# A change to a kernel

A Trainium2 kernel in Tile. Each change is traced through the code before it is run; then its result is given, and at the end why.

## The inputs

The reference program's inputs, by name, type and shape:

~~~text
x: float32 [16, 1024, 256]
adj: int32 [1024, 1024]
L0_gnn_mlp1_w: float32 [256, 512]
L0_gnn_mlp1_b: float32 [512]
L0_gnn_mlp2_w: float32 [512, 256]
L0_gnn_mlp2_b: float32 [256]
L0_gnn_W_fc: float32 [512, 512]
L0_gnn_a_fc: float32 [1024, 1]
L0_gnn_W_hand: float32 [256, 256]
L0_gnn_a_hand: float32 [512, 1]
L1_gnn_W: float32 [256, 256]
L1_gnn_a: float32 [512, 1]
~~~

## The kernel

This version passes the check below. Parts that the changes do not touch are left out, as marked.

~~~python
from contextlib import ExitStack
import concourse.bass as bass
import concourse.tile as tile
from concourse import mybir
from concourse._compat import with_exitstack
from concourse.masks import make_identity
F32 = mybir.dt.float32
BF16 = mybir.dt.bfloat16
I32 = mybir.dt.int32
U8 = mybir.dt.uint8
AF = mybir.ActivationFunctionType
OP = mybir.AluOpType
AX = mybir.AxisListType
PSUM = bass.MemoryType.PSUM
P = 128
HALF = 512
BIG = 1.0e30
EPS = 1e-5
SLOPE_A = 0.2
# ... lines 20 to 25 left out
def fast_path(ctx: ExitStack, tc: tile.TileContext, alarm, x, adj, w1, b1, w2, b2, w_fc, a_fc,
              w_hand, a_hand, w_l1, a_l1, out):
    nc = tc.nc
    NB, N, F = x.shape
    H = w1.shape[1]
    NT = N // P
    FC = F // P
    HC = H // P
    NH = N // HALF
    TH = HALF // P
    R = H + 2
    K = H + 1
    const = ctx.enter_context(tc.tile_pool(name="const", bufs=1))
    big = ctx.enter_context(tc.tile_pool(name="big", bufs=1))
    work = ctx.enter_context(tc.tile_pool(name="work", bufs=2))
    small = ctx.enter_context(tc.tile_pool(name="small", bufs=3))
    psum = ctx.enter_context(tc.tile_pool(name="psum", bufs=1, space=PSUM))
    dram = ctx.enter_context(tc.tile_pool(name="dram", bufs=1, space=bass.MemoryType.DRAM))
    def mm_psum(name):
        return psum.tile([P, HALF], F32, tag="mm", name=name, bufs=4)
    def tr_psum(name):
        return psum.tile([P, HALF], F32, tag="tr", name=name, bufs=2)
    def bc_psum(name):
        return psum.tile([P, NH * HALF], F32, tag="bc", name=name, bufs=1)
# ... lines 50 to 64 left out
    nc.gpsimd.affine_select(out=upto, in_=upto, pattern=[[1, P]], compare_op=OP.is_ge, fill=0.0,
                            base=0, channel_multiplier=-1)
    after = const.tile([P, P], F32, name="after")
# ... lines 68 to 76 left out
    def attention_weight(src, vec, kc, fo, parts, name):
        per = fo // parts
        extra = 2 // parts
        lo = 0 if parts == 2 else extra
# ... lines 81 to 89 left out
    def weight_columns(t, a_bc, kc, fo, parts):
        per = fo // parts
        lo = 0 if parts == 2 else 2
# ... lines 93 to 106 left out
    wfc_sb, wfc_columns = attention_weight(w_fc, a_fc, HC, H, 2, "wfc_sb")
    adj_sb = []
    for lo, n, tag, bufs in ((0, 4, "resT", 2), (4, 2, "onat", 1), (6, 2, "x", 3)):
        if tag == "x":
            x_second = load_x(1, "xn")
        a_t = big.tile([P, n, N], I32, tag=tag, name=f"adj_{lo}", bufs=bufs)
# ... lines 113 to 116 left out
    wh_sb, wh_columns = attention_weight(w_hand, a_hand, FC, F, 1, "wh_sb")
    wl_sb, wl_columns = attention_weight(w_l1, a_l1, FC, F, 1, "wl_sb")
# ... lines 119 to 121 left out
    def less_columns():
# ... lines 123 to 128 left out
    sorted_d = [nc.dram_tensor(f"sorted{k}", [N, R], F32, kind="Internal").ap() for k in range(2)]
    fine_d = [dram.tile([N + 1, 2 * K], F32, name=f"fine{k}") for k in range(2)]
    coarse_d = [dram.tile([P + 1, 2 * K], F32, name=f"coarse{k}") for k in range(2)]
    zero = work.tile([1, K], F32, tag="carry", name="zero", bufs=2)
# ... lines 133 to 141 left out
    def build_masks(t):
        a_t = adj_sb[t]
        valid = work.tile([P, N], BF16, tag="part", name=f"valid_{t}")
        count = small.tile([P, 1], F32, tag="count", name=f"count_{t}")
        nc.vector.tensor_scalar(valid, a_t, 0.0, None, op0=OP.is_gt, op1=OP.add, accum_out=count)
        junk = work.tile([P, N], U8, tag="junk", name=f"low_{t}", bufs=1)
        nc.scalar.activation(junk, a_t, AF.Relu, scale=-1.0, accum_out=wrong[:, 0, t:t + 1])
        nc.vector.tensor_scalar(wrong[:, 1, t:t + 1], count, 0.5, None, op0=OP.is_lt)
        nc.vector.tensor_scalar(valid, valid, wrong[:, 1, t:t + 1], None, op0=OP.max)
        pt = psum.tile([P, NT, P], BF16, tag="tr", name=f"mask_ps_{t}", bufs=2)
# ... lines 152 to 156 left out
    PAIR = 2 * P
    NQ = N // PAIR
    ATT = 8
    def at(lo, hi, steps):
        for i, step in enumerate(steps):
            table.append((lo + (hi - lo) * i / len(steps), len(table), step))
# ... lines 163 to 166 left out
    def cols(t2d, first=0, n=None):
        n = t2d.shape[1] if n is None else n
        return [t2d[:, first + u:first + u + 1] for u in range(n)]
    def row_broadcast(dst, col):
        for u in range(len(col)):
            nc.tensor.transpose(dst[:, u * P:(u + 1) * P], col[u].to_broadcast([P, P]), ident)
    class Norm:
# ... lines 174 to 193 left out
        def turn(self, t):
            h, u = divmod(t, TH)
            if self.hT is None:
                self.hT = big.tile([P, FC, N], F32, tag="hT", name=f"hT{self.name}", bufs=2)
# ... lines 198 to 206 left out
        def stats_steps(self, h):
            return [partial(self.stats, t) for t in tiles(h)] + [partial(self.root, h)]
        def turn_at(self, t0, h, ahead=2.5):
            at(t0 - ahead, t0 - ahead + 1.6, [partial(self.center, t) for t in tiles(h)])
            at(t0, t0 + 0.1, [partial(self.turn, t) for t in tiles(h)])
# ... lines 212 to 215 left out
    class Masked:
# ... lines 217 to 222 left out
        def project(self, t):
# ... lines 224 to 229 left out
            hT = self.get_hT()
# ... lines 231 to 234 left out
        def extremes(self):
            f2 = self.hm[:, :, 1]
            self.ext = small.tile([P, 2], F32, tag="ext", name=f"ext{self.name}")
            nc.vector.tensor_reduce(self.ext[:, 0:1], f2, AX.X, OP.max)
            nc.vector.tensor_reduce(self.ext[:, 1:2], f2, AX.X, OP.min)
        def vectors(self):
            slope = self.slope
            f1, f2 = self.hm[:, :, 0], self.hm[:, :, 1]
            ext_ps = tr_psum(f"extps{self.name}")
            row_broadcast(ext_ps[:, :2 * P], cols(self.ext))
            top = small.tile([P, 4], F32, tag="top", name=f"top{self.name}")
            nc.vector.tensor_reduce(top[:, 0:1], ext_ps[:, :P], AX.X, OP.max)
            nc.vector.tensor_reduce(top[:, 1:2], ext_ps[:, P:2 * P], AX.X, OP.min)
            g = small.tile([P, NT], F32, tag="g", name=f"g{self.name}")
            nc.vector.tensor_scalar(g, f1, top[:, 0:1], 0.0, op0=OP.add, op1=OP.max)
            nc.vector.tensor_scalar(top[:, 2:3], top[:, 0:1], slope - 1.0, None, op0=OP.mult)
            nc.vector.tensor_scalar(top[:, 3:4], top[:, 0:1], -slope, None, op0=OP.mult)
            nc.vector.scalar_tensor_tensor(trouble[:, 1:2], top[:, 0:1], top[:, 1:2],
                                           trouble[:, 1:2], op0=OP.subtract, op1=OP.max)
            self.qwd = qwd = small.tile([P, 3, NT], F32, tag="qwd", name=f"qwd{self.name}")
            nc.scalar.activation(qwd[:, 0, :], g, AF.Exp, scale=slope - 1.0)
            nc.scalar.activation(qwd[:, 1, :], f2, AF.Exp, bias=top[:, 2:3], scale=1.0 - slope)
            nc.scalar.activation(qwd[:, 2, :], f2, AF.Exp, bias=top[:, 3:4], scale=slope)
            nc.vector.tensor_scalar_max(qwd[:, 1, :], qwd[:, 1, :], W_MIN)
            nc.vector.tensor_scalar_max(qwd[:, 2, :], qwd[:, 2, :], D_MIN)
        def row(self):
            rows_ps = bc_psum(f"rowsps{self.name}")
            row_broadcast(rows_ps, cols(self.qwd[:, 0, :]))
            self.rows = work.tile([P, N], F32, tag="rows", name=f"rows{self.name}")
            nc.scalar.copy(self.rows, rows_ps)
        def scale(self, j):
            h = self.hm[:, j, 2:2 + F + self.ONES]
            nc.scalar.activation(h, h, AF.Copy, scale=self.qwd[:, 2, j:j + 1])
        def weight(self, q, j):
            a_t = big.tile([P, PAIR], F32, tag="att", name=f"att{self.name}_{q}_{j}", bufs=ATT)
            nc.vector.scalar_tensor_tensor(a_t, self.rows[:, q * PAIR:(q + 1) * PAIR],
                                           self.qwd[:, 1, j:j + 1],
                                           edge[:, j, q * PAIR:(q + 1) * PAIR], op0=OP.max,
                                           op1=OP.mult)
            self.att[q, j] = a_t
        def product(self, q, j):
            for t in (2 * q, 2 * q + 1):
                if j == 0:
                    self.out[t] = mm_psum(f"o{self.name}_{t}")
                nc.tensor.matmul(self.out[t][:, :F + self.ONES],
                                 lhsT=self.att[q, j][:, (t % 2) * P:(t % 2 + 1) * P],
                                 rhs=self.hm[:, j, 2:2 + F + self.ONES], start=(j == 0),
                                 stop=(j == NT - 1))
    class Gnn0(Masked):
        ONES = 2
        def finish(self, t):
            ps, name = self.out[t], f"{self.name}_{t}"
            rec = small.tile([P, 2], F32, tag="rec2", name=f"rec{name}")
            nc.vector.reciprocal(rec, ps[:, F:F + 2])
            e = work.tile([P, F], F32, tag="e2", name=f"e{name}", bufs=3)
            pos = work.tile([P, F], F32, tag="e1", name=f"pos{name}")
            nc.scalar.activation(e, ps[:, :F], AF.Relu, scale=rec[:, 1:2])
            nc.scalar.activation(pos, ps[:, :F], AF.Relu, scale=rec[:, 0:1])
            self.out[t] = e, pos
        def combine(self, t, o_nat):
            e, pos = self.out[t]
            nc.scalar.activation(e, e, AF.Exp, scale=-1.0)
            nc.scalar.activation(e, e, AF.Exp, bias=neg1)
# ... lines 298 to 300 left out
        def update(self, t, xt):
            nc.vector.scalar_tensor_tensor(xt[:, t, :], self.out[t], 0.0, xt[:, t, :], op0=OP.max,
                                           op1=OP.add)
    class Gnn1(Masked):
        def finish(self, t):
            ps = self.out[t]
            rec = small.tile([P, 1], F32, tag="rec1", name=f"rec{self.name}_{t}")
            nc.vector.reciprocal(rec, ps[:, F:F + 1])
            r = work.tile([P, F], F32, tag="e1", name=f"r{self.name}_{t}")
            nc.scalar.activation(r, ps[:, :F], AF.Relu, scale=rec)
# ... lines 311 to 313 left out
        def store(self, h, xt, b):
            nc.sync.dma_start(out[b, h * HALF:(h + 1) * HALF, :].rearrange("(t p) f -> p t f", p=P),
                              xt[:, h * TH:(h + 1) * TH, :])
    class Dense:
        def __init__(self, b):
            self.b = b
            self.resT = self.h_nat = self.oT = self.o_nat = None
            self.hps = {}
            self.writers, self.readers = [], []
            self.parts = {}
            self.got = {}
            self.dens = {}
        def mlp1(self, h, c, hT):
            if self.resT is None:
                self.resT = big.tile([P, HC, N], F32, tag="resT", name=f"resT_{self.b}", bufs=2)
            ps = mm_psum(f"m1_{self.b}_{h}_{c}")
            for kc in range(FC):
                nc.tensor.matmul(ps, lhsT=w1_sb[:, kc, c * P:(c + 1) * P],
                                 rhs=hT[:, kc, h * HALF:(h + 1) * HALF],
                                 start=(kc == 0), stop=(kc == FC - 1))
            nc.scalar.activation(self.resT[:, c, h * HALF:(h + 1) * HALF], ps, AF.Relu,
                                 bias=b1_sb[:, c:c + 1])
        def project(self, t, g):
            if self.h_nat is None:
                self.h_nat = big.tile([P, NT, 2, F + 1], F32, tag="seq", name=f"hnat_{self.b}",
                                      bufs=2)
                self.fs = small.tile([P, 2, NT], F32, tag="fs", name=f"fs_{self.b}")
            ps = mm_psum(f"h_{self.b}_{t}_{g}")
            for kc in range(HC):
                nc.tensor.matmul(ps[:, :F + 1], lhsT=self.resT[:, kc, t * P:(t + 1) * P],
                                 rhs=wfc_sb[:, kc, g, :], start=(kc == 0), stop=(kc == HC - 1))
            nc.scalar.copy(self.h_nat[:, t, g, :], ps[:, :F + 1])
            if g == 0:
                nc.gpsimd.tensor_copy(self.fs[:, 0, t:t + 1], self.h_nat[:, t, 0, F:])
                nc.gpsimd.memset(self.h_nat[:, t, 0, F:], 1.0)
        def columns(self):
            nc.vector.tensor_copy(self.fs[:, 1, :], self.h_nat[:, :, 1, F])
            self.ext = small.tile([P, 1], F32, tag="extd", name=f"extd_{self.b}")
            nc.vector.tensor_reduce(self.ext, self.fs[:, 1, :], AX.X, OP.max)
        def row(self):
            b, ext = self.b, self.ext
            r2_ps = bc_psum(f"r2ps_{b}")
            row_broadcast(r2_ps, cols(self.fs[:, 1, :]))
            self.r2 = work.tile([P, N], F32, tag="rows", name=f"r2_{b}")
            nc.scalar.copy(self.r2, r2_ps)
            ext_ps = tr_psum(f"extdps_{b}")
            row_broadcast(ext_ps[:, :P], [ext])
            self.top = small.tile([P, 3], F32, tag="topd", name=f"topd_{b}")
            nc.vector.tensor_reduce(self.top[:, 0:1], ext_ps[:, :P], AX.X, OP.max)
            nc.vector.tensor_scalar(self.top[:, 1:2], self.top[:, 0:1], -1.0, None, op0=OP.mult)
            nc.vector.tensor_scalar(self.top[:, 2:3], self.top[:, 0:1], -SLOPE_A, None,
                                    op0=OP.mult)
# ... lines 366 to 368 left out
        def rank(self, t):
            r2, rank = self.r2, self.ranks
            s = self.fs[:, 1, t:t + 1]
            junk = work.tile([P, N], U8, tag="junk", name=f"junk_{self.b}_{t}", bufs=1)
            if t:
                nc.vector.tensor_scalar(junk[:, :t * P], r2[:, :t * P], s, None, op0=OP.is_le,
                                        op1=OP.add, accum_out=rank[:, 0, t:t + 1])
            nc.vector.tensor_scalar(junk[:, t * P:], r2[:, t * P:], s, None, op0=OP.is_lt,
                                    op1=OP.add, accum_out=rank[:, 1, t:t + 1])
            nc.vector.scalar_tensor_tensor(junk[:, t * P:(t + 1) * P], r2[:, t * P:(t + 1) * P], s,
                                           after, op0=OP.is_equal, op1=OP.mult,
                                           accum_out=rank[:, 2, t:t + 1])
            nc.vector.scalar_tensor_tensor(self.place[:, t:t + 1], rank[:, 0, t:t + 1],
                                           rank[:, 1, t:t + 1], rank[:, 2, t:t + 1], op0=OP.add,
                                           op1=OP.add)
        def scatter(self, t):
            made = nc.gpsimd.indirect_dma_start(
                out=sorted_d[self.b % 2],
                out_offset=bass.IndirectOffsetOnAxis(ap=self.place[:, t:t + 1], axis=0),
                in_=self.h_nat[:, t].rearrange("p g f -> p (g f)"), in_offset=None)
            if self.b >= 2:
                for reader in dense[self.b - 2].readers:
                    wait_for(made, reader, "the buffer is read")
            for other in self.writers:
                tc.declare_no_dep(made.ins, other.ins, query=mybir.DependencyQuery.ANY_SYNC,
                                  reason="distinct rows")
            self.writers.append(made)
        def query(self):
            f1 = self.fs[:, 0, :]
            self.q = small.tile([P, NT], F32, tag="qd", name=f"qd_{self.b}")
            nc.vector.tensor_scalar(self.q, f1, self.top[:, 0:1], 0.0, op0=OP.add, op1=OP.max)
            nc.scalar.activation(self.q, self.q, AF.Exp, scale=SLOPE_A - 1.0)
            self.signs = small.tile([P, NT], F32, tag="signs", name=f"signs_{self.b}")
        def sign(self, t):
            junk = work.tile([P, N], mybir.dt.int8, tag="junk2", name=f"junk2_{self.b}_{t}",
                             bufs=1)
            nc.scalar.activation(junk, self.r2, AF.Sign, bias=self.fs[:, 0, t:t + 1],
                                 accum_out=self.signs[:, t:t + 1])
        def count(self):
            self.k = k = small.tile([P, 2, NT], I32, tag="k", name=f"k_{self.b}")
            nc.vector.tensor_scalar(k[:, 0, :], self.signs, -0.5, N / 2, op0=OP.mult, op1=OP.add)
            nc.vector.tensor_scalar(k[:, 1, :], k[:, 0, :], 3, None, op0=OP.arith_shift_right)
        def read_sorted(self):
            self.xs = big.tile([P, NT, R], F32, tag="seq", name=f"xs_{self.b}", bufs=2)
            rows = sorted_d[self.b % 2].rearrange("(p r) f -> p r f", p=P)
            for h in range(2):
                reader = nc.sync.dma_start(self.xs[:, half(h)], rows[:, half(h)])
                for made in self.writers:
                    wait_for(reader, made, "rows of the buffer")
                self.readers.append(reader)
        def sums_begin(self):
            b = self.b
            self.bd = small.tile([P, 2, NT], F32, tag="bd", name=f"bd_{b}")
            self.tt = big.tile([P, NT, K], F32, tag="seq", name=f"tt_{b}", bufs=2)
            self.all_t = work.tile([P, K], F32, tag="part", name=f"all_{b}")
            nc.gpsimd.memset(self.tt[:, 0, :], 0.0)
        def sums_weights(self, h):
            f2 = self.xs[:, half(h), K]
            nc.scalar.activation(self.bd[:, 1, half(h)], f2, AF.Exp, bias=self.top[:, 2:3],
                                 scale=SLOPE_A)
            nc.scalar.activation(self.bd[:, 0, half(h)], f2, AF.Exp, bias=self.top[:, 1:2],
                                 scale=1.0)
        def sum_before(self, r):
            xs, bd, tt = self.xs, self.bd, self.tt
            if r == 0:
                nc.vector.tensor_scalar(tt[:, 1, :], xs[:, 0, :K], bd[:, 1, 0:1], None, op0=OP.mult)
            else:
                nc.vector.scalar_tensor_tensor(tt[:, r + 1, :] if r + 1 < NT else self.all_t,
                                               xs[:, r, :K], bd[:, 1, r:r + 1], tt[:, r, :],
                                               op0=OP.mult, op1=OP.add)
        def write_before(self):
            nc.sync.dma_start(fine_d[self.b % 2][:N, :K].rearrange("(p r) f -> p r f", p=P),
                              self.tt)
        def sum_behind(self, r):
            xs, bd = self.xs, self.bd
            if r == NT - 1:
                nc.vector.tensor_scalar(xs[:, r, :K], xs[:, r, :K], bd[:, 0, r:r + 1], None,
                                        op0=OP.mult)
            else:
                nc.vector.scalar_tensor_tensor(xs[:, r, :K], xs[:, r, :K], bd[:, 0, r:r + 1],
                                               xs[:, r + 1, :K], op0=OP.mult, op1=OP.add)
        def write_behind(self):
            nc.sync.dma_start(fine_d[self.b % 2][:N, K:].rearrange("(p r) f -> p r f", p=P),
                              self.xs[:, :, :K])
        def carry(self, s):
            lhsT, total = ((upto, self.all_t), (after, self.xs[:, 0, :]))[s]
            carry = work.tile([P, K], F32, tag="carry", name=f"carry_{self.b}_{s}", bufs=2)
            for lo, n in ((0, F + 1), (F + 1, F)):
                ps = mm_psum(f"carry_{self.b}_{s}_{lo}")
                nc.tensor.matmul(ps[:, :n], lhsT=lhsT, rhs=total[:, lo:lo + n], start=True,
                                 stop=True)
                nc.scalar.copy(carry[:, lo:lo + n], ps[:, :n])
            coarse = coarse_d[self.b % 2]
            nc.sync.dma_start(coarse[:P, K:] if s else coarse[1:P + 1, :K], carry)
        def gather(self, h, coarse, u):
            if h not in self.got:
                self.got[h] = big.tile([P, TH, 2 * K], F32, tag="seq", name=f"got_{self.b}_{h}",
                                       bufs=2)
            t = h * TH + u
            nc.gpsimd.indirect_dma_start(
                out=self.got[h][:, u, :], out_offset=None,
                in_=(coarse_d if coarse else fine_d)[self.b % 2][:, :],
                in_offset=bass.IndirectOffsetOnAxis(ap=self.k[:, coarse, t:t + 1], axis=0),
                **({"compute_op": OP.add} if coarse else {}))
        def share(self, h):
            got = self.got[h]
            qh = self.q[:, h * TH:(h + 1) * TH]
            den = self.dens[h] = small.tile([P, 2, TH], F32, tag="den", name=f"den_{self.b}_{h}")
            nc.vector.tensor_mul(den[:, 0, :], got[:, :, F], qh)
            nc.vector.tensor_add(den[:, 0, :], den[:, 0, :], got[:, :, K + F])
            nc.vector.reciprocal(den[:, 0, :], den[:, 0, :])
            nc.vector.tensor_mul(den[:, 1, :], den[:, 0, :], qh)
        def mean(self, h, u):
            got, den, name = self.got[h], self.dens[h], f"{self.b}_{h}_{u}"
            part = work.tile([P, K], F32, tag="part", name=f"part_{name}")
            nc.scalar.activation(part, got[:, u, :K], AF.Copy, scale=den[:, 1, u:u + 1])
# ... lines 485 to 490 stand in the diff
            for u in range(TH):
                nc.tensor.transpose(ps[:, u * P:(u + 1) * P], self.hps[h, u][:, lo:lo + P], ident)
            e = work.tile([P, HALF], F32, tag="e2", name=f"e_{self.b}_{h}_{c}", bufs=3)
            nc.vector.tensor_scalar_min(e, ps, 0.0)
            nc.scalar.activation(e, e, AF.Exp)
            nc.scalar.activation(e, e, AF.Exp, bias=neg1)
            self.parts[h, c] = ps, e
        def merge_end(self, h, c):
            ps, e = self.parts.pop((h, c))
            dst = self.resT[:, c, h * HALF:(h + 1) * HALF]
            nc.vector.scalar_tensor_tensor(e, ps, 0.0, e, op0=OP.max, op1=OP.add)
            nc.gpsimd.tensor_add(dst, dst, e)
        def mlp2(self, h, c):
            if self.oT is None:
                self.oT = big.tile([P, FC, N], F32, tag="hT", name=f"oT_{self.b}", bufs=2)
            ps = mm_psum(f"m2_{self.b}_{h}_{c}")
            for kc in range(HC):
                nc.tensor.matmul(ps, lhsT=w2_sb[:, kc, c * P:(c + 1) * P],
                                 rhs=self.resT[:, kc, h * HALF:(h + 1) * HALF],
                                 start=(kc == 0), stop=(kc == HC - 1))
            nc.scalar.activation(self.oT[:, c, h * HALF:(h + 1) * HALF], ps, AF.Relu,
                                 bias=b2_less[:, c:c + 1])
        def natural(self, q):
            if self.o_nat is None:
                self.o_nat = big.tile([P, NT, F], F32, tag="onat", name=f"onat_{self.b}", bufs=1)
            ps = tr_psum(f"on_{self.b}_{q}")
            for u in range(2):
                for c in range(FC):
                    t = 2 * q + u
                    nc.tensor.transpose(ps[:, u * F + c * P:u * F + (c + 1) * P],
                                        self.oT[:, c, t * P:(t + 1) * P], ident)
            nc.scalar.activation(self.o_nat[:, 2 * q:2 * q + 2, :],
                                 ps.rearrange("p (u f) -> p u f", u=2), AF.Identity, bias=neg1)
    PERIOD = 142.0
    BETWEEN = (86.0, 88.3, 90.6, 92.9, 94.7, 96.4, 97.5, 99.5)
    xn = {0: x_first, 1: x_second}
    xs = {}
    norm1, norm2, dense, gnn0, gnn1 = {}, {}, {}, {}, {}
    def load_first(b):
        xn[b] = load_x(b, "xn")
    def load_again(b):
        xs[b] = load_x(b, "x")
    for b in range(NB):
        dense[b] = Dense(b)
        norm1[b] = Norm(lambda b=b: xn[b], b, 0)
        norm2[b] = Norm(lambda b=b: xs[b], b, 1)
        gnn0[b] = Gnn0(lambda b=b: dense[b].oT, wh_sb, SLOPE_A, b, "a")
        gnn1[b] = Gnn1(lambda b=b: norm2[b].hT, wl_sb, SLOPE_B, b, "b")
    def each(f, *ranges):
        out = [()]
        for r in ranges:
            out = [o + (i,) for o in out for i in r]
        return [partial(f, *o) for o in out]
    def first_norm(t0, b):
        n = norm1[b]
        at(t0 - 29.5, t0 - 28.5, n.stats_steps(0))
        at(t0 - 13, t0 - 9, n.stats_steps(1))
        n.turn_at(t0 - 22, 0, 4)
        n.turn_at(t0 + 0.2, 1, 4)
    def first_mlp(t0, b):
        d = dense[b]
        steps = [lambda h=h, c=c: d.mlp1(h, c, norm1[b].hT) for h in range(NH) for c in range(HC)]
        at(t0 + 0.7, t0 + 8, steps[:HC])
        at(t0 + 78.1, t0 + 85, steps[HC:])
    def dense_rows(t0, b):
        for t in range(NT):
            at(t0 + BETWEEN[t], t0 + BETWEEN[t], [partial(dense[b].project, t, 1)])
    def dense_begin(t0, b):
        d = dense[b]
        at(t0 - 38.5, t0 - 38.5, [d.columns])
        at(t0 - 31.5, t0 - 31.5, [d.row])
        at(t0 - 28, t0 - 12, each(d.rank, range(NT)))
        at(t0 - 33, t0 - 30.5, [partial(d.project, t, 0) for t in range(2)])
        at(t0 - 21, t0 - 8, [partial(d.project, t, 0) for t in range(2, NT)])
        scatter_steps.append(d.scatter)
        at(t0 - 18.5, t0 - 4.5, each(scatter_steps[-1], range(NT)))
        at(t0 - 6, t0 - 6, [d.query])
        at(t0 - 4, t0 - 4, [d.read_sorted])
    def dense_sums(t0, b):
        d = dense[b]
        at(t0 - 3, t0 - 3, [d.sums_begin])
        at(t0 + 8.5, t0 + 28, each(d.sign, range(NT)))
        for h in range(2):
            at(t0 + 6.5 + 4 * h, t0 + 6.5 + 4 * h, [partial(d.sums_weights, h)])
            at(t0 + 7.5 + 5 * h, t0 + 12.5 + 5 * h, each(d.sum_before, tiles(h)))
        at(t0 + 18, t0 + 18, [d.write_before])
# ... lines 577 to 595 stand in the diff
        at(t0 + 141.9, t0 + 141.9, [m.extremes])
    def weights(m, q, lo, hi):
        at(lo, hi, each(m.weight, [q], range(NT)))
    def masked_first(t0, b):
        m, n = gnn0[b], norm2[b]
        at(t0 + 1, t0 + 1, [m.vectors])
        at(t0 + 4, t0 + 4, [m.row])
        at(t0 + 4.5, t0 + 10, each(m.scale, range(NT)))
        weights(m, 0, t0 + 5.5, t0 + 10)
        at(t0 + 3, t0 + 3, [partial(load_again, b)])
        at(t0 + 4.5, t0 + 11, each(dense[b].natural, range(NT // 2)))
        at(t0 + 11, t0 + 39, each(m.product, range(NQ), range(NT)))
        for q in range(1, NQ):
            weights(m, q, t0 + 5.5 + 7 * q, t0 + 12 + 7 * q)
        for t in range(NT):
            lo = t0 + 18.2 + 7 * (t // 2) + 0.6 * (t % 2)
            at(lo, lo, [partial(m.finish, t)])
            at(lo + 1.2, lo + 1.2, [lambda t=t: m.combine(t, dense[b].o_nat)])
            at(lo + 5.2, lo + 5.2, [lambda t=t: m.update(t, xs[b])])
            at(lo + 9, lo + 9, [partial(n.stats, t)])
        for h in range(NH):
            at(t0 + 36 + 15 * h, t0 + 36 + 15 * h, [partial(n.root, h)])
    def second_norm(t0, b):
        n, m = norm2[b], gnn1[b]
        n.turn_at(t0 + 53.3, 0)
        n.turn_at(t0 + 67.3, 1)
        at(t0 + 71, t0 + 78, each(m.project, range(NT)))
        at(t0 + 78.5, t0 + 78.5, [m.extremes])
        at(t0 + 82, t0 + 82, [m.vectors])
        at(t0 + 113, t0 + 125, each(m.scale, range(NT)))
    def masked_second(t0, b):
        m = gnn1[b]
        at(t0 + 31.5, t0 + 31.5, [m.row])
        at(t0 + 39, t0 + 67, each(m.product, range(NQ), range(NT)))
        for q in range(NQ):
            weights(m, q, t0 + 33.5 + 7 * q, t0 + 38.9 + 7 * q)
        for t in range(NT):
            lo = t0 + 46.2 + 7 * (t // 2) + 0.6 * (t % 2)
            at(lo, lo, [partial(m.finish, t)])
            at(lo + 1.5, lo + 1.5, [lambda t=t: m.update(t, xs[b])])
        for h in range(NH):
# ... lines 637 to 662 stand in the diff
        base = b * PERIOD
        masked_first(base, b)
        second_norm(base, b)
        masked_second(base + PERIOD, b)
        if b + 1 < NB:
            dense_sums(base, b + 1)
            dense_end(base, b + 1)
        if b + 2 < NB:
            first_mlp(base, b + 2)
            dense_rows(base, b + 2)
            dense_begin(base + PERIOD, b + 2)
        if b + 3 < NB:
            at(base + 73, base + 73, [partial(load_first, b + 3)])
            first_norm(base + PERIOD, b + 3)
    scatters, last = [], None
    engine = mybir.EngineType
    with tc.manual_schedule(engines={engine.PE, engine.DVE, engine.Activation, engine.SP}):
        for _, _, step in sorted(table, key=lambda entry: entry[:2]):
            traced = nc.cur_bb.bb.instructions
            n = len(traced)
            step()
            is_scatter = getattr(step, "func", None) in scatter_steps
            for ins in traced[n:]:
                if ins.engine != engine.Pool:
                    continue
                before = [] if last is None else [last]
                if is_scatter:
                    scatters.append(ins)
                else:
                    before, scatters, last = before + scatters, [], ins
                for other in before:
                    tc.add_manual_dep(ins, other.name,
                                      mybir.DependencyInfo(mybir.DependencyClass.NoSync,
                                                           mybir.DependencyReason.DATA),
                                      reason="order of GpSimd")
    nc.vector.tensor_reduce(trouble[:, 0:1], wrong.rearrange("p s t -> p (s t)"), AX.X, OP.max)
    nc.vector.tensor_scalar(trouble[:, 0:1], trouble[:, 0:1], 0.0, None, op0=OP.is_gt)
    nc.vector.tensor_scalar(trouble[:, 1:2], trouble[:, 1:2], SPREAD, None, op0=OP.is_gt)
    nc.vector.tensor_max(trouble[:, 0:1], trouble[:, 0:1], trouble[:, 1:2])
    all_ps = tr_psum("all_ps")
    row_broadcast(all_ps[:, :P], [trouble[:, 0:1]])
    nc.vector.tensor_reduce(trouble[:, 1:2], all_ps[:, :P], AX.X, OP.max)
    nc.vector.tensor_copy(alarm, trouble[0:1, 1:2])
@with_exitstack
def general_path(ctx: ExitStack, tc: tile.TileContext, x, adj, w1, b1, w2, b2, w_fc, a_fc,
                  w_hand, a_hand, w_l1, a_l1, out):
    nc = tc.nc
    NB, N, F = x.shape
    H = w1.shape[1]
    NT = N // P
    FC = F // P
    HC = H // P
    NH = N // HALF
    TH = HALF // P
    const = ctx.enter_context(tc.tile_pool(name="const", bufs=1))
    big = ctx.enter_context(tc.tile_pool(name="big", bufs=1))
    work = ctx.enter_context(tc.tile_pool(name="work", bufs=2))
    small = ctx.enter_context(tc.tile_pool(name="small", bufs=3))
    psum = ctx.enter_context(tc.tile_pool(name="psum", bufs=1, space=PSUM))
    def mm_psum(name):
        return psum.tile([P, HALF], F32, tag="mm", name=name, bufs=4)
    def tr_psum(name):
        return psum.tile([P, HALF], F32, tag="tr", name=name, bufs=2)
    def bc_psum(name):
        return psum.tile([P, NH, HALF], F32, tag="bc", name=name, bufs=1)
    def load_x(b):
        xt = big.tile([P, NT, F], F32, tag="x", name=f"x_{b}", bufs=2)
# ... lines 730 to 744 left out
    b1_sb = const.tile([P, HC], F32, name="b1_sb")
# ... lines 746 to 750 left out
    def attention_weight(src, vec, kc, fo, parts, first, name):
        per = fo // parts
        t = const.tile([P, kc, parts, per + first], F32, name=name)
        for g in range(parts):
# ... lines 755 to 757 left out
        a_bc = big.tile([P, 2, fo], F32, tag="hnat", name=name + "_a", bufs=1)
        nc.sync.dma_start(a_bc.rearrange("p s f -> p (s f)"), broadcast_rows(vec, 2 * fo))
        for s in range(2):
            col = t[:, :, s, 0] if parts == 2 else t[:, :, 0, s]
            for c in range(kc):
                acc = small.tile([P, 2], F32, tag="wacc", name="wacc")
                for g in range(parts):
                    junk = work.tile([P, HALF], F32, tag="w", name="wjunk")
                    nc.vector.scalar_tensor_tensor(
                        junk[:, :per], t[:, c, g, first:], 1.0,
                        a_bc[:, s, g * per:(g + 1) * per], op0=OP.mult, op1=OP.mult,
                        accum_out=acc[:, g:g + 1])
                if parts == 2:
# ... lines 771 to 774 left out
    wfc_sb = attention_weight(w_fc, a_fc, HC, H, 2, 1, "wfc_sb")
    w2_sb = const.tile([P, HC, F], F32, name="w2_sb")
# ... lines 777 to 779 left out
    valid = [const.tile([P, NT, N], U8, name=f"valid{k}") for k in range(2)]
    masked = [const.tile([P, NT, N], U8, name=f"masked{k}") for k in range(2)]
    empty = [const.tile([P, NT], F32, name=f"empty{k}") for k in range(2)]
    def build_masks(t):
        for h in range(NH):
            a_t = work.tile([P, HALF], I32, tag="w", name="adj_t")
            nc.sync.dma_start(a_t, adj[t * P:(t + 1) * P, h * HALF:(h + 1) * HALF])
            for k, cmp in enumerate((OP.is_gt, OP.not_equal)):
                nc.vector.tensor_scalar(valid[k][:, t, h * HALF:(h + 1) * HALF], a_t, 0.0, None,
                                        op0=cmp)
        for k in range(2):
            some = small.tile([P, 1], F32, tag="some", name="some")
            nc.vector.tensor_reduce(some, valid[k][:, t, :], AX.X, OP.max)
            nc.vector.tensor_scalar(empty[k][:, t:t + 1], some, 1.0, BIG, op0=OP.subtract,
                                    op1=OP.mult)
            miss = work.tile([P, N], BF16, tag="e1", name="miss")
            nc.vector.tensor_scalar(miss, valid[k][:, t, :], 0.0, some, op0=OP.is_equal,
                                    op1=OP.mult)
            pt = psum.tile([P, NT, P], BF16, tag="tr", name="mask_ps", bufs=2)
# ... lines 799 to 801 left out
    def norm_transpose(xt, b, which):
# ... lines 803 to 810 left out
        hT = big.tile([P, FC, N], F32, tag="hT", name=f"hT{which}_{b}", bufs=2)
        for h in range(NH):
            ps = [tr_psum(f"nt{which}_{b}_{h}_{c}") for c in range(FC)]
            for u in range(TH):
                t = h * TH + u
                hn = work.tile([P, F], F32, tag="hn", name=f"hn{which}_{b}_{t}")
                nc.vector.tensor_scalar(hn, xt[:, t, :], mv[:, t, 0:1], rstd[:, t:t + 1],
                                        op0=OP.subtract, op1=OP.mult)
                for c in range(FC):
                    nc.tensor.transpose(ps[c][:, u * P:(u + 1) * P], hn[:, c * P:(c + 1) * P], ident)
            for c in range(FC):
                nc.scalar.activation(hT[:, c, h * HALF:(h + 1) * HALF], ps[c], AF.Relu)
        return hT
    def row_broadcast(dst, col):
        for u in range(len(col)):
            nc.tensor.transpose(dst[:, u * P:(u + 1) * P], col[u].to_broadcast([P, P]), ident)
    def cols(t2d, first=0, n=None):
        n = t2d.shape[1] if n is None else n
        return [t2d[:, first + u:first + u + 1] for u in range(n)]
    def dense_attention(h_nat, b, resT):
        f1, f2 = h_nat[:, :, 0, 0], h_nat[:, :, 1, 0]
        r2 = bc_psum(f"r2d_{b}")
        row_broadcast(r2.rearrange("p a n -> p (a n)"),
                      [h_nat[:, t, 1, 0:1] for t in range(NT)])
        top = small.tile([P, 3], F32, tag="top", name=f"top_{b}")
        nc.vector.tensor_reduce(top[:, 0:1], r2.rearrange("p a n -> p (a n)"), AX.X, OP.max)
        nc.vector.tensor_scalar(top[:, 1:2], top[:, 0:1], -1.0, None, op0=OP.mult)
        nc.vector.tensor_scalar(top[:, 2:3], top[:, 0:1], -SLOPE_A, None, op0=OP.mult)
        bd = small.tile([P, 2, NT], F32, tag="bd", name=f"bd_{b}")
        nc.scalar.activation(bd[:, 0, :], f2, AF.Exp, bias=top[:, 1:2], scale=1.0)
        nc.scalar.activation(bd[:, 1, :], f2, AF.Exp, bias=top[:, 2:3], scale=SLOPE_A)
        s = small.tile([P, NT], F32, tag="s", name=f"s_{b}")
        nc.vector.tensor_scalar(s, f1, top[:, 0:1], None, op0=OP.add)
        m = small.tile([P, NT], F32, tag="m", name=f"m_{b}")
        nc.vector.scalar_tensor_tensor(m, s, SLOPE_A, s, op0=OP.mult, op1=OP.max)
        ac = small.tile([P, 2, NT], F32, tag="ac", name=f"ac_{b}")
        nc.vector.tensor_sub(ac[:, 0, :], s, m)
        nc.vector.scalar_tensor_tensor(ac[:, 1, :], s, SLOPE_A, m, op0=OP.mult, op1=OP.subtract)
        nc.scalar.activation(ac, ac, AF.Exp)
        for h in range(NH):
            rows_ps = bc_psum(f"rows_{b}_{h}")
            row_broadcast(rows_ps[:, 0, :], cols(ac[:, 0, :], h * TH, TH))
            row_broadcast(rows_ps[:, 1, :], cols(ac[:, 1, :], h * TH, TH))
            rows = work.tile([P, 2, HALF], F32, tag="rows", name=f"rowsd_{b}_{h}")
            nc.scalar.copy(rows, rows_ps)
            att = []
            part = work.tile([P, HALF], F32, tag="part", name=f"part_{b}_{h}", bufs=1)
            for j in range(NT):
                w = work.tile([P, HALF], F32, tag="w", name=f"wd_{b}_{h}_{j}")
                nc.scalar.activation(w, rows[:, 1, :], AF.Copy, scale=bd[:, 1, j:j + 1])
                a_t = big.tile([P, HALF], F32, tag="att", name=f"attd_{b}_{h}_{j}", bufs=16)
                nc.vector.scalar_tensor_tensor(a_t, rows[:, 0, :], bd[:, 0, j:j + 1], w,
                                               op0=OP.mult, op1=OP.max)
                if j == 1:
                    nc.vector.tensor_add(part, att[0], a_t)
# ... lines 866 to 869 left out
            def products(c):
                accs[c] = mm_psum(f"acc_{b}_{h}_{c}")
                lo = 1 + (c % 2) * P
# ... lines 873 to 880 left out
            rec = small.tile([P, TH], F32, tag="rec", name=f"rec_{b}_{h}")
# ... lines 882 to 886 left out
            for c in range(HC):
# ... lines 888 to 890 left out
                hp = work.tile([P, HALF], F32, tag="e1", name=f"hp_{b}_{h}_{c}")
# ... lines 892 to 898 left out
    def project(hT, w_sb, kc, name):
# ... lines 900 to 908 left out
    def masked_attention(hm, k, slope, name, finish):
        f1, f2 = hm[:, :, 0], hm[:, :, 1]
# ... lines 911 to 917 left out
        nc.scalar.activation(g, r2f, AF.Identity, bias=lift[:, 1:2])
# ... lines 919 to 933 left out
        for h in range(NH):
# ... lines 935 to 937 left out
            rows = work.tile([P, 2, HALF], F32, tag="rows", name=f"rows_{name}_{h}")
            nc.scalar.copy(rows, rows_ps)
            att = []
            for j in range(NT):
                w = work.tile([P, HALF], F32, tag="w", name=f"w_{name}_{h}_{j}")
                nc.scalar.activation(w, rows[:, 1, :], AF.Identity, bias=sf2[:, j:j + 1])
                a_t = big.tile([P, HALF], F32, tag="att", name=f"att_{name}_{h}_{j}", bufs=16)
                nc.vector.scalar_tensor_tensor(a_t, rows[:, 0, :], hm[:, j, 1:2], w, op0=OP.add,
                                               op1=OP.max)
                nc.vector.scalar_tensor_tensor(a_t, masked[k][:, j, h * HALF:(h + 1) * HALF], -BIG,
                                               a_t, op0=OP.mult, op1=OP.min)
# ... lines 949 to 956 left out
    def mlp1(hT, b):
        resT = big.tile([P, HC, N], F32, tag="resT", name=f"resT_{b}", bufs=1)
        for h in range(NH):
            for c in range(HC):
                ps = mm_psum(f"m1_{b}_{h}_{c}")
                for kc in range(FC):
                    nc.tensor.matmul(ps, lhsT=w1_sb[:, kc, c * P:(c + 1) * P],
                                     rhs=hT[:, kc, h * HALF:(h + 1) * HALF],
                                     start=(kc == 0), stop=(kc == FC - 1))
                nc.scalar.activation(resT[:, c, h * HALF:(h + 1) * HALF], ps, AF.Relu,
                                     bias=b1_sb[:, c:c + 1])
        return resT
    def fc_tile(b):
        return big.tile([P, NT, 2, F + 1], F32, tag="hnat", name=f"hnat_{b}", bufs=1)
# ... lines 971 to 978 left out
    def mlp2(resT, b):
        oT = big.tile([P, FC, N], F32, tag="hT", name=f"oT_{b}", bufs=2)
        for h in range(NH):
            for c in range(FC):
# ... lines 983 to 987 left out
                nc.scalar.activation(oT[:, c, h * HALF:(h + 1) * HALF], ps, AF.Relu,
                                     bias=b2_sb[:, c:c + 1])
# ... lines 990 to 1001 left out
    def finish_gnn0(xt, o_nat, b):
        def finish(t, ps):
            rec = small.tile([P, 1], F32, tag="rec1", name=f"rec0_{b}_{t}")
# ... lines 1005 to 1015 left out
    def finish_gnn1(xt, b):
        def finish(t, ps):
            rec = small.tile([P, 1], F32, tag="rec1", name=f"rec1_{b}_{t}")
# ... lines 1019 to 1028 left out
    h_nat = fc_tile(0)
    project_fc(resT, h_nat, 0, range(NT))
    for b in range(NB):
# ... lines 1032 to 1042 left out
        if more:
            h_nat = fc_tile(b + 1)
# ... lines 1045 to 1049 left out
def two_layer_gat(tc, *args):
    nc = tc.nc
    with tc.tile_pool(name="alarm", bufs=1) as pool:
# ... lines 1053 to 1075 left out
~~~

## The check

Each version is built for the chip and then run in the instruction-level simulator with its race detector on. The run must end, and the outputs must be finite and agree with the reference within bounds. A version can fail by a data race, a semaphore race, a deadlock, NaN or inf, wrong values, a read of memory that it has not written, or a refusal by the build. The simulator fills memory that was never written with NaN and refuses most reads of bytes that still belong to an earlier tile. Tile gives a tile its slot at its first write; tiles of one tag take their slots in the order in which the code first writes them, while other ready work may be reordered; a deadlock over slots is found when the kernel is built.

## Change 1, to the kernel above

~~~diff
--- before.py
+++ after.py
@@ -485,6 +485,46 @@
             hp = self.hps[h, u] = work.tile([P, K], F32, tag="hp", name=f"hp_{name}", bufs=TH)
             nc.vector.scalar_tensor_tensor(hp, got[:, u, K:], den[:, 0, u:u + 1], part,
                                            op0=OP.mult, op1=OP.add)
+        def vectors(self):
+            b, f1, f2 = self.b, self.fs[:, 0, :], self.fs[:, 1, :]
+            ext_ps = tr_psum(f"extdps_{b}")
+            row_broadcast(ext_ps[:, :P], [self.ext])
+            top = small.tile([P, 3], F32, tag="topd", name=f"topd_{b}")
+            nc.vector.tensor_reduce(top[:, 0:1], ext_ps[:, :P], AX.X, OP.max)
+            nc.vector.tensor_scalar(top[:, 1:2], top[:, 0:1], -1.0, None, op0=OP.mult)
+            nc.vector.tensor_scalar(top[:, 2:3], top[:, 0:1], -SLOPE_A, None, op0=OP.mult)
+            self.q = small.tile([P, NT], F32, tag="qd", name=f"qd_{b}")
+            nc.vector.tensor_scalar(self.q, f1, top[:, 0:1], 0.0, op0=OP.add, op1=OP.max)
+            nc.scalar.activation(self.q, self.q, AF.Exp, scale=SLOPE_A - 1.0)
+            self.bd = small.tile([P, 2, NT], F32, tag="bd", name=f"bd_{b}")
+            nc.scalar.activation(self.bd[:, 0, :], f2, AF.Exp, bias=top[:, 1:2])
+            nc.scalar.activation(self.bd[:, 1, :], f2, AF.Exp, bias=top[:, 2:3], scale=SLOPE_A)
+        def query_row(self):
+            q_ps = bc_psum(f"qps_{self.b}")
+            row_broadcast(q_ps, cols(self.q))
+            self.rows = work.tile([P, N], F32, tag="rows", name=f"rowsd_{self.b}")
+            nc.scalar.copy(self.rows, q_ps)
+        def weight(self, q, j):
+            a_t = self.got[q, j] = big.tile([P, PAIR], F32, tag="att",
+                                            name=f"attd_{self.b}_{q}_{j}", bufs=ATT)
+            nc.vector.tensor_scalar(a_t, self.rows[:, q * PAIR:(q + 1) * PAIR],
+                                    self.bd[:, 1, j:j + 1], self.bd[:, 0, j:j + 1],
+                                    op0=OP.mult, op1=OP.max)
+        def product(self, t, j):
+            for g in range(2):
+                if j == 0:
+                    self.parts[t, g] = mm_psum(f"od_{self.b}_{t}_{g}")
+                nc.tensor.matmul(self.parts[t, g][:, :F + 1],
+                                 lhsT=self.got[t // 2, j][:, (t % 2) * P:(t % 2 + 1) * P],
+                                 rhs=self.h_nat[:, j, g, :], start=(j == 0), stop=(j == NT - 1))
+        def product_mean(self, t):
+            a, b = self.parts[t, 0], self.parts[t, 1]
+            rec = small.tile([P, 1], F32, tag="rec1", name=f"recd_{self.b}_{t}")
+            nc.vector.reciprocal(rec, a[:, F:F + 1])
+            hp = self.hps[divmod(t, TH)] = work.tile([P, K], F32, tag="hp",
+                                                     name=f"hpd_{self.b}_{t}", bufs=TH)
+            nc.scalar.activation(hp[:, :F + 1], a[:, :F + 1], AF.Copy, scale=rec)
+            nc.vector.tensor_scalar(hp[:, F + 1:], b[:, :F], rec, None, op0=OP.mult)
         def merge(self, h, c):
             ps = tr_psum(f"hpT_{self.b}_{h}_{c}")
             lo = c * P + (c >= HC // 2)
@@ -577,19 +617,24 @@
         at(t0 + 18, t0 + 32, each(d.sum_behind, range(NT - 1, -1, -1)))
         at(t0 + 32, t0 + 32, [d.write_behind])
         at(t0 + 33, t0 + 33, [d.count])
-        at(t0 + 49, t0 + 49, each(d.carry, range(2)))
+        at(t0 + 50.5, t0 + 50.5, each(d.carry, range(2)))
     def dense_end(t0, b):
-        d, m = dense[b], gnn0[b]
+        d = dense[b]
         for h in range(NH):
             at(t0 + 48 + 4 * h, t0 + 52 + 4 * h, each(d.gather, [h], [0], range(TH)))
             at(t0 + 58 + 7 * h, t0 + 65 + 7 * h, each(d.gather, [h], [1], range(TH)))
-            lo = t0 + 78 + 6 * h
+            lo = t0 + 78 + 13.4 * h
             at(lo, lo, [partial(d.share, h)])
             lo = t0 + 78.2 + 14 * h
             at(lo, lo + 1.5, each(d.mean, [h], range(TH)))
-            lo = t0 + 85 + 13.2 * h
-            at(lo, lo + 9.2, each(d.merge, [h], range(HC)))
-            at(lo + 2.5, lo + 11.7, each(d.merge_end, [h], range(HC)))
+        for h in range(NH):
+            merges(t0 + 85 + 13.2 * h, d, h)
+        second_mlp(t0, b)
+    def merges(lo, d, h):
+        at(lo, lo + 9.2, each(d.merge, [h], range(HC)))
+        at(lo + 2.5, lo + 11.7, each(d.merge_end, [h], range(HC)))
+    def second_mlp(t0, b):
+        d, m = dense[b], gnn0[b]
         for i, lo in enumerate((102.5, 104.8, 113, 116.5)):
             at(t0 + lo, t0 + lo, [partial(d.mlp2, i // FC, i % FC)])
         at(t0 + 135, t0 + 142, each(m.project, range(NT)))
@@ -637,26 +682,39 @@
             at(t0 + 56 + 14 * h, t0 + 56 + 14 * h, [lambda h=h: m.store(h, xs[b], b)])
     base = -1 * PERIOD
     n, d = norm1[0], dense[0]
-    at(base - 80, base - 76, n.stats_steps(0) + n.stats_steps(1))
-    n.turn_at(base - 73, 0, 2)
-    n.turn_at(base - 72.5, 1, 2)
-    at(base - 72, base - 72, [wfc_columns])
-    at(base - 72, base - 57, [lambda h=h, c=c: d.mlp1(h, c, norm1[0].hT)
-                              for h in range(NH) for c in range(HC)])
-    at(base - 63.5, base - 44, each(build_masks, range(NT)))
-    at(base - 57, base - 43, each(d.project, range(NT), [1]))
-    at(base - 43.5, base - 43.5, [wh_columns, wl_columns])
-    at(base - 28, base - 28, [less_columns])
-    dense_begin(base, 0)
+    at(base - 29, base - 25, n.stats_steps(0) + n.stats_steps(1))
+    n.turn_at(base - 22, 0, 2)
+    n.turn_at(base - 21.5, 1, 2)
+    at(base - 21, base - 21, [wfc_columns])
+    at(base - 21, base - 6, [lambda h=h, c=c: d.mlp1(h, c, norm1[0].hT)
+                             for h in range(NH) for c in range(HC)])
+    at(base - 12.5, base + 7, each(build_masks, range(NT)))
+    at(base - 6, base + 8, each(d.project, range(NT), [1]))
+    at(base + 8, base + 22, each(d.project, range(NT), [0]))
+    at(base + 12, base + 12, [d.columns])
+    at(base + 12, base + 12, [wh_columns, wl_columns])
     n = norm1[1]
-    at(base - 11, base - 7, n.stats_steps(0) + n.stats_steps(1))
-    n.turn_at(base - 3, 0, 2)
-    n.turn_at(base - 2.5, 1, 2)
-    first_mlp(base, 1)
-    dense_sums(base, 0)
-    dense_end(base, 0)
-    at(base + 10, base + 10, [partial(load_first, 2)])
-    dense_rows(base, 1)
+    at(base + 14, base + 20, n.stats_steps(0) + n.stats_steps(1))
+    n.turn_at(base + 23, 0, 2)
+    n.turn_at(base + 23.5, 1, 2)
+    steps = [lambda h=h, c=c: dense[1].mlp1(h, c, norm1[1].hT)
+             for h in range(NH) for c in range(HC)]
+    at(base + 24, base + 38, steps)
+    at(base + 25, base + 25, [d.vectors])
+    at(base + 28, base + 28, [d.query_row])
+    at(base + 39, base + 39, [less_columns])
+    for t in range(NT):
+        lo = base + 40 + 7.1 * t
+        at(lo, lo + 7, each(d.product, [t], range(NT)))
+        at(lo + 8.2 + 1.6 * (t == TH), lo + 8.2 + 1.6 * (t == TH), [partial(d.product_mean, t)])
+    for q in range(NQ):
+        lo = base + 33 + 14.2 * q + 2.5 * (q > 0)
+        at(lo, lo + 6, each(d.weight, [q], range(NT)))
+    merges(base + 71, d, 0)
+    merges(base + 99.2, d, 1)
+    second_mlp(base, 0)
+    at(base + 30, base + 30, [partial(load_first, 2)])
+    at(base + 92, base + 103, each(dense[1].project, range(NT), [1]))
     first_norm(base + PERIOD, 2)
     dense_begin(base + PERIOD, 1)
     for b in range(NB):
~~~

### Trace

1. Hunks in order.
 - Hunk 1 adds `Dense.vectors`, `query_row`, `weight`, `product` and `product_mean`. Tags touched are tr, topd, qd, bd, bc, rows, att (8), mm (4), rec1 and hp (4). The dicts `got` and `parts` gain new keys.
 - Hunk 2 moves `carry` from t0+49 to t0+50.5 and `share(1)` from t0+84 to t0+91.4. It splits out `merges` and `second_mlp`.
 - Hunk 3 shifts the prologue by 51, moves the column helpers, and replaces rank/scatter/gather for batch 0 by direct products. `dense[1].mlp1` becomes one block, and `dense[1].project(t, 1)` runs at base+92..103.

2. Arithmetic of batch 0. Can the direct weight differ from the sorted form? With s = f1+f2, the weight divided by exp(f1+top) is max(exp(f2-top), exp(0.2(f2-top))·exp(-0.8(f1+top))). That is `max(rows*bd1, bd0)`, with `op0=OP.mult, op1=OP.max` in that order. If f1+top is below 0, q clips to 1. Since f2 ≤ top, bd1 ≥ bd0, so every weight carries the same factor and the quotient is unchanged. Values agree.

3. Layout. `row_broadcast(q_ps, cols(self.q))` puts query node u*128+i in column u*128+i on every partition. `a_t` has key j*128+p on its partitions and 256 queries in its columns, so `lhsT=...[(t % 2) * P:...]` yields queries of tile t. `rhs=self.h_nat[:, j, g, :]` has F+1 columns. For g=0 column F is 1.0 by `nc.gpsimd.memset(self.h_nat[:, t, 0, F:], 1.0)`, so `a[:, F]` is the denominator. For g=1 column F is f2 and is dropped by `b[:, :F]`. The FC head split gives H=2F and K=2F+1, so hp receives F+1 and then F columns with no gap. `merge` reads from `c * P + (c >= HC // 2)`, which skips the ones column. Closed.

4. Who writes the inputs of `vectors` at base+25? `fs[:, 1]` and `ext` come from `columns` at base+12; the last `project(t, 1)` is at -6+14·7/8 = 6.25. `fs[:, 0]` comes from `project(t, 0)`, last at 8+12.25 = 20.25. `query_row` at 28 follows q, and weights from 33 follow rows and bd. All are written before the read.

5. mm slots, four of them. Product t starts at 40+7.1t and takes two; its mean is at +8.2.
 - t=0: 40, mean 48.2. t=1: 47.1 takes slots 3 and 4. t=2: 54.2, after 48.2.
 - t=4: 68.4, mean 78.2 (the extra 1.6). t=5: 75.5, mean 83.7. t=6: 82.6, after 78.2.
 - t=7: 89.7; mean(6) 90.8, mean(7) 97.9.
 `dense[1].project(0, 1)` asks for an mm slot at 92, when only t=7 holds two. mlp2 starts at 102.5. No request finds four live tiles whose readers are traced later. The two groups a and b have separate 2 KiB tiles, so the second `start` cannot clear the first's bits.

6. att slots, eight of them. weight(q, j) is at 33+14.2q+2.5(q>0)+0.75j. weight(1, j) at 49.7+0.75j needs the last reader of attd_0_j, product(1, j) at 47.1+0.875j: j=0 gives 47.1 < 49.7, and j=7 gives 53.2 < 54.95. For q=2, 63.9 against 61.3. For q=3, 78.1 against 75.5, and for j=7 83.35 against 81.6. Forward direction: weight(1, 0) 49.7 precedes product(2, 0) 54.2, and weight(3, 7) 83.35 precedes product(6, 7) at 88.7. weight(0, 7) is 38.25, before 40. Closed in both directions.

7. hp slots, four. hpd_4 is first written at 78.2 and needs hpd_0 released. The readers are merge(0, c) at 71, 73.3, 75.6 and 77.9. The last is 0.3 ahead, exactly what `1.6 * (t == TH)` buys; without it the mean at 76.6 would wait on a later transpose. merge(0, 0) at 71 follows mean(3) at 69.5. mean(5) is 83.7. merge(1, 0) at 99.2 follows mean(7) at 97.9. Closed.

8. Does `parts` collide? `merge` stores `self.parts[h, c]` over keys such as (0, 0) and (1, 1). The product entries for t=0 and 1 were last read at 48.2 and 55.3, before 71. Keys (2..7, g) never meet h in {0,1}. `got` has tuple keys only in batch 0, and `gather` is never called there.

9. tr slots, two. merge/merge_end pairs run at 71/73.5, 73.3/75.8, 75.6/78.1 and 77.9/80.4, so at most two are live. The second set ends at 108.6; `row` of dense[1] comes at 110.5 and the turns of norm1[2] at about 120. mlp2 for h=1 at 113 follows merge_end(1, 3) at 108.6.

10. Large tags. seq: h_nat_0 from -6, h_nat_1 at 92 in the other slot, xs_1 at 138 after product(7) at 95.8. tt_1 at 139 follows the scatters, which end near 135.75. hT: norm1[0], norm1[1] (23, last read about 36), oT_0 at 102.5, norm1[2] at 120; each finds a released slot. resT: adj_0 is last read by build_masks before 7, and resT_1 starts at 24. resT_2 starts at about 142.7, after the last mlp2 at 116.5. x: load_first(2) at 30 follows the last centering of x_second near 23. The load's tag lines are left out, but the order matches the passing one.

11. Later batches. xs is read by `carry`, now at 50.5; got_1 is first written at t0+52 and needs that seq slot. 50.5 < 52, and got_0 at 48 takes tt's slot, free from 18. The coarse gathers start at 58. In the mm tag, the masked pair started at 46 or 53 holds two at 50.5, since finish(1) is at 46.8. share(1) at 91.4 precedes mean(1, 0) at 92.2 and follows its gathers (up to 72). h_nat of the next batch at 86 needs got_0, released by mean(0, 3) near 79.3.

12. Removed scatter and reads of batch 0. For b=2, `for reader in dense[self.b - 2].readers` iterates an empty list; batch 0 neither wrote nor read `sorted_d[0]`, so nothing is left unordered. `ranks`, `place` and `r2` are needed only by steps that batch 0 no longer calls. The fine and coarse buffers are first used by batches 1 and 2.

13. Moved helpers. `wh_columns` at 12 is well before the gnn0 project at 135. `less_columns` at 39 precedes mlp2 at 102.5, which reads b2_less. Their bodies are left out, so a tile held across the new order cannot be checked; nothing printed shows one.

14. Operand rules. `weight` uses two fp32 `[P, 1]` scalars of one dtype, as the Trainium skill's scalar operand section asks. In `product_mean` VectorE and ScalarE read PSUM with one tensor input each and write SBUF. ScalarE's read of a waits for `rec`, which orders it behind the reciprocal on that bank; VectorE reads b in another bank. Per the Trainium skill's PSUM page two engines on one bank × quadrant at once collide, and this pair is kept apart. GpSimd gets no PSUM operand.

15. Weighing. No fault was found. The riskiest new access is hpd_4's first write at 78.2 over hpd_0, closed by merge(0, 3) at 77.9; next is got_1 at t0+52 over xs, closed by carry at t0+50.5. The remaining risk sits in the hidden helper bodies. The forecast is a pass.

Verdict before the run: it passes the check (chance of passing: 88 in 100).

### Result

The version passed the check.

## Why change 1 passed

A near version deadlocked:

~~~text
DeadlockException: Deadlock detected!
Tile hpd_0_4_903 (needed by I-905, InstTensorScalarPtr from kernel.py::527) is waiting for a slot of tag 'hp' of pool 'work' (bufs=4); all of that tag's slots are held by hpd_0_0_770, hpd_0_1_805, hpd_0_2_832, hpd_0_3_867.
Tile hpT_0_0_2_935 (needed by I-936, InstMatmult from kernel.py::532) is waiting for a slot of tag 'tr' of pool 'psum' (bufs=2); all of that tag's slots are held by hpT_0_0_0_888, hpT_0_0_1_914.
If the tiles on a line above must be live at the same time, raise bufs= for their tag or give some of them another tag.
  line 1130, in kernel: with tile.TileContext(nc) as tc:
~~~

From that version to this one:

~~~diff
--- before.py
+++ after.py
@@ -707,13 +707,13 @@
         lo = base + 40 + 7.1 * t
         at(lo, lo + 7, each(d.product, [t], range(NT)))
-        at(lo + 8.2, lo + 8.2, [partial(d.product_mean, t)])
+        at(lo + 8.2 + 1.6 * (t == TH), lo + 8.2 + 1.6 * (t == TH), [partial(d.product_mean, t)])
     for q in range(NQ):
-        lo = base + 33 + 14.2 * q
+        lo = base + 33 + 14.2 * q + 2.5 * (q > 0)
         at(lo, lo + 6, each(d.weight, [q], range(NT)))
-    merges(base + 76, d, 0)
+    merges(base + 71, d, 0)
     merges(base + 99.2, d, 1)
     second_mlp(base, 0)
     at(base + 30, base + 30, [partial(load_first, 2)])
-    at(base + 97, base + 110, each(dense[1].project, range(NT), [1]))
+    at(base + 92, base + 103, each(dense[1].project, range(NT), [1]))
     first_norm(base + PERIOD, 2)
     dense_begin(base + PERIOD, 1)
~~~

The easiest break is the `hp` tag. `product_mean` makes each `hpd` tile with `bufs=TH`, which is 4, so the tile for t=4 needs a slot that only the transposes of `merge(0, c)` release. The last of those, `merge(0, 3)`, reads all four tiles. With `merges(base + 71, d, 0)` it is traced at 71+6.9 = 77.9. The term `1.6 * (t == TH)` puts the mean at 68.4+8.2+1.6 = 78.2.

The near version had `merges(base + 76, d, 0)`, so `merge(0, 3)` stood at 82.9 while the mean stood at 76.6. Its message shows `hpd_0_4` waiting on all four earlier `hpd` tiles, and `hpT_0_0_2` waiting on `hpT_0_0_0` and `hpT_0_0_1`. Those two are freed by `merge_end`, whose VectorE instruction is traced at 78.5 or later. It is likely held behind I-905 in the manual order of DVE, which closes the cycle; the message does not name that link.

In this version `merge_end(0, 0)` at 73.5 and `merge_end(0, 1)` at 75.8 precede `merge(0, 2)` at 75.6 and `merge(0, 3)` at 77.9 respectively. The deciding rule is a slot taken at first write under a fixed engine order. The first half is stated in the check, the second comes from the code's `tc.manual_schedule`, and the message shows the two waits.

On a chip. No chip run of this version is shown, and a pass in the simulator leaves that open.

The trace in hindsight. The forecast was right. Step 7 decided it: it placed the mean at 78.2 against `merge(0, 3)` at 77.9 and gave the margin of 0.3. Step 9 supplied the other half, the two `tr` slots and their `merge_end` times. One detail is false: step 11 lets a masked pair started at 53 hold mm slots at 50.5, but only the pair started at 46 can, and its conclusion that two slots are held still stands. Step 7 took 76.6 with the merges left at 71 and foresaw a wait; that single alteration was not run. The near version had the merges at 76 as well. The pass settles step 13's doubt about the left-out helper bodies and step 10's about the tag of `load_first` as far as the simulator goes. Both steps had rested on left-out lines.

To carry over. When steps move in a manually ordered schedule, check each tag's next first write against the last reader of whichever tile holding one of its slots is released first. Check too whether that reader waits on a second tag whose release comes later on the blocked engine.
